# A change to a kernel

A Trainium2 kernel in raw Bass. Each change is traced through the code before it is run; then its result is given, and at the end why.

## The inputs

From the reference program:

~~~python
kernel_name = 'mk_gnn_ffn_d2_gnn_r32_ca5d2a'
~~~

The reference program's inputs, by name, type and shape:

~~~text
x: float32 [3125, 256]
src: int32 [50000]
dst: int32 [50000]
edge_weight: float32 [50000]
L0_gnn_weight: float32 [256, 256]
L0_ffn_router_w: float32 [8, 256]
L0_ffn_w1: float32 [8, 682, 256]
L0_ffn_w2: float32 [8, 256, 682]
L0_ffn_w3: float32 [8, 682, 256]
L1_gnn_W: float32 [256, 256]
L1_gnn_b: float32 [256]
L1_ffn_gamma: float32 [256]
L1_ffn_beta: float32 [256]
L1_ffn_Wr: float32 [256, 8]
L1_ffn_br: float32 [8]
L1_ffn_W1: float32 [8, 256, 512]
L1_ffn_b1: float32 [8, 512]
L1_ffn_W2: float32 [8, 512, 256]
L1_ffn_b2: float32 [8, 256]
~~~

## The kernel

This version passes the check below. Parts that the changes do not touch are left out, as marked.

~~~python
import concourse.bass as bass
from concourse import mybir
from contextlib import ExitStack
FP32 = mybir.dt.float32
FP16 = mybir.dt.float16
BF16 = mybir.dt.bfloat16
I32 = mybir.dt.int32
U16 = mybir.dt.uint16
ALU = mybir.AluOpType
ACT = mybir.ActivationFunctionType
AX = mybir.AxisListType
P = 128
NODES, C = 3125, 256
EDGES = 50000
NT = 26
FULL = NODES // P
REST = NODES - FULL * P
ROWS = NT * P
NB = FULL + 1
EC = 392
PADKEY = NT * P
CHUNKS = 392
PAIRS = CHUNKS + NB - 1
RANK_AT = 6
GU = 16
HT = PAIRS // GU
BEHIND = 3
RING = 36
GS = 8
XB = 98
W2_EARLY = 6
CP = 152
SLOTS = P * CHUNKS
MID = 1600
SU = 4
DU = 14
E8 = 8
H0 = 682
H0C = 6
H0R = H0 - 5 * P
H1 = 512
TT = 56
TP = 4
XS = [2, 4]
XC = C + 8
LAG = 5
LATE = 2
FT = NT // TP
TR = NT - FT * TP
DIRECT = 24
PRE = 56
GP = (EC - PRE) // TT
EPS = 1e-5
BIG = 3.0e38
HALF = H0 // 2
CLAMPED = "table() limits the offsets to those of the last tile or expert before they are stored"
class Chain:
    def __init__(self, eng, sem):
        self.eng, self.sem, self.n, self.i, self.per, self.start = eng, sem, 0, None, 0, 0
    def __call__(self, ins, wait=True):
        ins.then_inc(self.sem, 1)
        self.n += 1
        if wait:
            self.sync()
    def at(self):
        if self.i is None:
            return self.n
        return self.i * self.per + (self.start + self.n)
    def sync(self, lag=0):
        self.eng.wait_ge(self.sem, self.at() - lag)
    def loop(self, count, per, body, lo=0, at_block=False):
        if lo == 0:
            body(0)
            lo = 1
        entry = self.n
        with (whole_block if at_block else plain_loop)(self.eng, lo, count) as i:
            self.n, self.i, self.per, self.start = 0, i, per, entry - lo * per
            body(i)
            assert self.n == per, (self.n, per)
            self.i, self.n = None, entry + (count - lo) * per
def after(eng, sem, value):
    if isinstance(value, int) and value <= 0:
        return
    eng.wait_ge(sem, value)
def whole_block(eng, lo, count):
    return eng.bass.Fori(lo, count, engines=bass.OrderedEngineSet([eng.engine]), head_slot={eng.engine: 0})
def turns(eng, count, body, peel=1, at_block=False):
    for i in range(peel):
        body(i)
    with (whole_block if at_block else plain_loop)(eng, peel, count) as i:
        body(i)
def plain_loop(eng, lo, count):
    return eng.Fori(lo, count)
def gnn_moe_program(nc, x_in, src, dst, edge_weight, w_gnn0, router0, w13_0, w2_0,
                    w_gnn1, b_gnn1, gamma, beta, wr1, br1, w1_1, b1_1, w2_1, b2_1, out):
    ctx = ExitStack()
    with ctx:
        def sb(name, shape, dt=FP32):
            return ctx.enter_context(nc.sbuf_tensor(name, shape, dt))
        def sem(name):
            return ctx.enter_context(nc.semaphore(name))
        def dram(name, shape):
            return nc.dram_tensor(name, shape, FP32, kind="Internal").ap()
        support_t = dram("support_t", (ROWS, C))
        u1_t = dram("u1_t", (ROWS, C))
        u2_t = dram("u2_t", (ROWS, C))
        xn_t = [dram("xn0_t", (ROWS, C)), dram("xn1_t", (ROWS, XC))]
        y_t = dram("y_t", (TT * P, C))
        acc_t = dram("acc_t", (ROWS, C))
        sorted_t = [dram("sorted0_t", (SLOTS, 3)), dram("sorted1_t", (SLOTS + EC, 2))]
        tables = [support_t, u1_t, u2_t]
        X = sb("X", [P, NT * C])
        A = sb("A", [P, NT * C])
        W = sb("W", [P, 34112])
        S = sb("S", [P, 6 * C])
        iota_f = sb("iota_f", [P, P])
        ident = sb("ident", [P, P])
        below = sb("below", [P, P])
        ones = sb("ones", [P, P])
        iota_h = sb("iota_h", [P, PAIRS], FP16)
        pcol = sb("pcol", [P, 1])
        low_s = [sb("low0", [P, PAIRS]), sb("low1", [P, PAIRS])]
        idx_s = [sb("idx0", [P, CHUNKS], I32), sb("idx1", [P, CHUNKS], I32)]
        wgt_s = sb("wgt_s", [P, PAIRS])
        goff_sb = sb("goff_sb", [97, PAIRS + 4], U16)
        goff = [goff_sb[0:1, :], goff_sb[32:33, :]]
        ring_at = [goff_sb[64:65, 0:PAIRS], goff_sb[96:97, 0:PAIRS]]
        due_sb = sb("due_sb", [33, PAIRS], U16)
        due = [due_sb[0:1, :], due_sb[32:33, :]]
        bucket_of = sb("bucket_of", [P, PAIRS], FP16)
        chunk_of = sb("chunk_of", [P, PAIRS], FP16)
        consts = sb("consts", [P, 7])
        block_rows, tail, spare_row = consts[:, 0:4], consts[:, 4:6], consts[:, 6:7]
        dinv = sb("dinv", [P, NT])
        dinv2 = sb("dinv2", [P, NT])
        mv = sb("mv", [P, NT, 2])
        rstd = sb("rstd", [P, NT])
        stats = S[:, 0:NT // 2 * 6].rearrange("p (t n) -> p t n", n=6)
        small = sb("small", [P, 192])
        x3 = X[:, :].rearrange("p (t c) -> p t c", c=C)
        a3 = A[:, :].rearrange("p (t c) -> p t c", c=C)
        ps = ctx.enter_context(nc.psum_tensor("ps", [P, 8, 512], FP32))
        def slots(area, at):
            return area[:, at:at + TP * C].rearrange("p (s c) -> p s c", s=TP)
        ot = slots(S, 0)
        exp_out = slots(S, 0)
        def earr(k):
            return X[:, k * EC:(k + 1) * EC]
        key_f, val_f, oth_f, wh_f, wm_f, wl_f, lane_f, chunk_f, pos_f, t1_f, t2_f = [earr(k) for k in range(11)]
        key_i, oth_i, t1_i, t2_i = [earr(k).bitcast(I32) for k in range(11, 15)]
        w_f = earr(15)
        assert 16 * EC <= NT * C
        words0 = X[:, 11 * EC:11 * EC + 3 * CP].rearrange("p (t w) -> p t w", w=3)
        back0 = X[:, 0:3 * CHUNKS].rearrange("p (t w) -> p t w", w=3)
        behind0 = X[0:NB - 1, 6 * EC:6 * EC + PAIRS]
        HOP0 = E8 * 2 * 2 * H0
        kept = W[:, HOP0 + RING * C + 4 * P:HOP0 + RING * C + 4 * P + 4 * EC]
        words1 = kept[:, 0:2 * EC].rearrange("p (t w) -> p t w", w=2)
        place1 = kept[:, 2 * EC:3 * EC].bitcast(I32)
        key1 = kept[:, 3 * EC:4 * EC]
        ta1, tb1, pos1 = [S[:, k * EC:(k + 1) * EC] for k in range(3)]
        behind1 = S[0:NB - 1, 0:PAIRS]
        oc = A[:, 0:SU * CHUNKS // 2].bitcast(BF16).rearrange("p (s n) -> p s n", s=SU)
        LO = SU * CHUNKS // 2
        Lh = A[:, LO:LO + SU * 2 * 64].bitcast(FP16).rearrange("p (s k n) -> p s k n", s=SU, k=2)
        LB = LO + SU * 2 * 64
        Lb = A[:, LB:LB + SU * 4 * 64].bitcast(BF16).rearrange("p (s k n) -> p s k n", s=SU, k=4)
        low_oh = S[:, 0:DU * 64].bitcast(BF16).rearrange("p (s n) -> p s n", s=DU)
        tile_oh = S[:, DU * 64:DU * 64 + DU * NT // 2].bitcast(BF16).rearrange("p (s n) -> p s n", s=DU)
        ZW = CHUNKS // 4
        zero = A[:, NT * C - ZW:NT * C]
        W13N = 2 * 2 * H0
        W2N = H0C * C
        W13 = W[:, 0:E8 * W13N]
        W2 = W[:, E8 * W13N:E8 * (W13N + W2N)]
        wg0 = S[:, TP * C:TP * C + 2 * C].rearrange("p (k n) -> p k n", k=2)
        rwT = sb("rwT", [P, 2, E8])
        x0 = W[:, E8 * (W13N + W2N) - NT * C:E8 * (W13N + W2N)].rearrange("p (t c) -> p t c", c=C)
        assert NT * C <= E8 * W2N
        in_bucket = W13[:, 0:NB * EC].rearrange("p (b t) -> p b t", b=NB)
        runs = W13[:, NB * EC:2 * NB * EC].rearrange("p (b t) -> p b t", b=NB)
        o = 0
        def wslice(n):
            nonlocal o
            o += n
            return W[:, o - n:o]
        W1b = wslice(E8 * 2 * H1)
        W2b = wslice(E8 * 4 * C)
        b1b = wslice(E8 * H1)
        b2b = wslice(E8 * C)
        wgT = wslice(2 * C).rearrange("p (k n) -> p k n", k=2)
        bg = wslice(C)
        gamT = wslice(2)
        betT = wslice(2)
        wr_s = wslice(2 * E8).rearrange("p (k n) -> p k n", k=2)
        br_s = wslice(E8)
        HOP1 = o
        rows1 = wslice(RING * C)
        oh1 = wslice(4 * P)
        rows0 = W[:, HOP0:HOP0 + RING * C]
        oh0 = W[:, HOP0 + RING * C:HOP0 + RING * C + 4 * P]
        hop_base = (HOP0, HOP1, HOP1)
        hop_rows = [r.rearrange("p (g c) -> p g c", g=RING) for r in (rows0, rows1, rows1)]
        hop_oh = [r.rearrange("p (g c) -> p g c", g=4) for r in (oh0, oh1, oh1)]
        def spread_space(area, at):
            takes = area[:, at:at + 4 * PAIRS].rearrange("p (k j) -> p k j", k=4)
            turned = area[:, at + 4 * PAIRS:at + 4 * PAIRS + 8 * P].rearrange("p (n k l) -> p n k l", n=2, k=4)
            return takes, turned
        spread_in = [spread_space(X, 1664), spread_space(W, 0)]
        key_c = [X[:, 4352:4352 + CHUNKS], S[:, 512:512 + CHUNKS]]
        wgt_c = X[:, 4744:4744 + CHUNKS]
        PA = 3072 + 2 * H0
        passed = [A[:, k * C:(k + 1) * C] for k in range(NT // 2)]
        U1_PARTS = ((0, NT // 2), (NT // 2, FT * TP), (FT * TP, NT))
        def all_tiles(area, at):
            return area[:, at:at + NT * C].rearrange("p (t c) -> p t c", c=C)
        assert 2 * TP * C + NT * C <= RING * C
        xn = [slots(A, PA), all_tiles(rows0, 0), a3, all_tiles(rows1, RING * C - NT * C)]
        u1 = all_tiles(rows1, 0)
        xT = [slots(A, PA + TP * C), slots(A, TP * C), slots(rows1, TP * C), slots(A, TP * C)]
        inv_lane = [A[:, k * NB * 64:(k + 1) * NB * 64].bitcast(FP16).rearrange("p (t n) -> p t n", t=NB) for k in range(2)]
        INV = P
        inv_tile = [S[:, INV + k * NB * TT // 2:INV + (k + 1) * NB * TT // 2].bitcast(FP16).rearrange("p (t n) -> p t n", t=NB)
                    for k in range(2)]
        xs = [[A[:, k * C:(k + 1) * C] for k in range(2)], [X[:, k * XC:(k + 1) * XC] for k in range(4)]]
        fT = A[:, 512:512 + C]
        sil = A[:, 768:768 + H0]
        hh = A[:, 1450:1450 + H0]
        hT = A[:, 2132:2132 + H0C * P]
        ys = [A[:, 2900:2900 + 2 * C].rearrange("p (s c) -> p s c", s=2),
              X[:, 4 * XC:4 * XC + 4 * C].rearrange("p (s c) -> p s c", s=4)]
        yg = A[:, 0:2 * TP * C].rearrange("p (s k c) -> p s k c", s=TP, k=2)
        keptA = A[:, 3412:3412 + 4 * EC]
        words1A = keptA[:, 0:2 * EC].rearrange("p (t w) -> p t w", w=2)
        place1A = keptA[:, 2 * EC:3 * EC].bitcast(I32)
        key1A = keptA[:, 3 * EC:4 * EC]
        back1 = A[:, 5000:5000 + 2 * CHUNKS].rearrange("p (t w) -> p t w", w=2)
        R = 5100
        lg = A[:, R:R + NT * E8].rearrange("p (t e) -> p t e", e=E8)
        pr = A[:, R + 208:R + 416].rearrange("p (t e) -> p t e", e=E8)
        ta = A[:, R + 416:R + 624].rearrange("p (t e) -> p t e", e=E8)
        tb = A[:, R + 624:R + 832].rearrange("p (t e) -> p t e", e=E8)
        MS = A[:, R + 832:R + 832 + 2 * NT * E8].rearrange("p (e c) -> p e c", e=E8)
        v1 = A[:, R + 1248:R + 1248 + NT]
        v2 = A[:, R + 1274:R + 1274 + NT]
        v3 = A[:, R + 1300:R + 1300 + NT]
        fpos = A[:, R + 1326:R + 1326 + 2 * NT]
        ft1 = A[:, R + 1378:R + 1378 + 2 * NT]
        ft2 = A[:, R + 1430:R + 1430 + 2 * NT]
        run = A[:, TP * C:TP * C + 2 * NT * E8]
# ... lines 251 to 268 left out
        dve_step = sem("dve_step")
# ... lines 270 to 309 left out
        sort_ready = [sem(f"sort{k}_ready") for k in range(2)]
        proj = [{n: sem(f"proj{k}_{n}") for n in ("xn", "tr", "xt", "mm", "ev")} for k in range(4)]
        support_out = [sem(f"support_out{s}") for s in range(2)]
        routed = sem("routed")
# ... lines 314 to 328 left out
        NI = NT // 2
        def tile(ap3, t):
            if isinstance(t, int):
                return ap3[:, t, :]
            return ap3[:, bass.ds(t, 1), :].rearrange("p a c -> p (a c)")
        def col(ap2, t):
            return ap2[:, bass.ds(t, 1)] if not isinstance(t, int) else ap2[:, t:t + 1]
        def stores_of(h):
            return 16 * (FT + (1 if h < TR // 2 else 0))
        ON_DVE, ON_PE, ON_SP = (mybir.EngineType.DVE,), (mybir.EngineType.PE,), (mybir.EngineType.SP,)
        def in_registers(engine, row, lo, n, most):
            part = row[0:1, lo:lo + n] if isinstance(lo, int) else row[0:1, bass.ds(lo, n)]
            _, regs = nc.values_load_multi_w_load_instructions(part, engines=engine, min_val=0, max_val=most,
                                                              skip_runtime_bounds_check_because=CLAMPED)
            return regs
        def dues_in_registers(engine, row, lo):
            part = row[0:1, lo:lo + 8] if isinstance(lo, int) else row[0:1, bass.ds(lo, 8)]
            _, regs = nc.values_load_multi_w_load_instructions(part, engines=engine, min_val=1, max_val=CHUNKS)
            return regs
        def placed_in(columns, g):
            return sum(16 for c in range(columns) if c // 4 % 4 == g)
        @block.sync
        def _(sp):
            def load_x(to):
                for half in range(2):
                    part = slice(half * NI * C, (half + 1) * NI * C)
                    sp.dma_start(to[:, part], x_in[:, part]).then_inc(x_half_loaded[half], 16)
# ... lines 356 to 365 left out
            def store_tiles(table, from_slots, ready, done):
                rows = table.rearrange("(t p) c -> p t c", p=P)[:, :, 0:C]
                def turn(i, halves=2):
                    for h in range(halves):
                        q = TP * i + 2 * h
                        sp.wait_ge(ready, q + 2)
                        sp.nop(nofuse=True)
                        sp.dma_start(rows[:, q:q + 2, :] if isinstance(q, int) else rows[:, bass.ds(q, 2), :],
                                     from_slots[:, 2 * h:2 * h + 2, :]).then_inc(done[h], 16)
                turns(sp, FT, turn)
                turn(FT, TR // 2)
            store_tiles(support_t, ot, proj[0]["ev"], support_out)
            def store_halves(m, k):
                rows = xn_t[m].rearrange("(t p) c -> p t c", p=P)[:, :, 0:C]
                for h in range(2):
                    sp.wait_ge(proj[k]["xn"], NI * (h + 1))
                    sp.dma_start(rows[:, h * NI:(h + 1) * NI, :], xn[k][:, h * NI:(h + 1) * NI, :]).then_inc(xn_stored[m][h], 16)
            sp.wait_ge(ranked[0], 1)
# ... lines 384 to 394 left out
            def pairs(h, lo, hi):
                def turn(i):
                    come = dues_in_registers(ON_SP, due[min(h, 1)], 8 * i)
                    for g in range(8):
                        sp.wait_ge(arrived[h], come[g])
                        sp.sem_inc(pair_ready[h], 1)
                if hi - lo == 1:
                    turn(lo)
                else:
                    with sp.Fori(lo, hi) as i:
                        turn(i)
            sp.wait_ge(chunks_ready, 1)
            pairs(0, 0, 1)
            sp.wait_ge(hops_mm[0], 1)
            load_x(X)
            pairs(0, 1, PAIRS // 8)
            sp.wait_ge(hops_added[0], PAIRS)
            sp.wait_ge(ranked[1], 1)
            sp.wait_ge(relu_added, 2)
            sp.dma_start(keptA, kept).then_inc(kept_loaded, 16)
            store_halves(0, 1)
            yr = y_t.rearrange("(t p) c -> t p c", p=P)
            def store_y(q, s):
                sp.wait_ge(ffn[0]["ys"], q + 1)
                sp.nop(nofuse=True)
                row = yr[q, :, :] if isinstance(q, int) else yr[bass.ds(q, 1), :, :].rearrange("t p c -> (t p) c")
                sp.dma_start(row, ys[0][:, s, :]).then_inc(ys_stored[s], 16)
            with sp.Fori(0, TT // 2) as i:
                for s in range(2):
                    store_y(2 * i + s, s)
            for g in range(4):
                sp.wait_ge(placed[1][g], placed_in(EC, g))
            sp.dma_start(back1, sorted_t[1][0:SLOTS, :].rearrange("(p n) w -> p n w", p=P)).then_inc(placed_back[1], 16)
            sp.wait_ge(ffn[0]["y"], TT)
            sp.dma_start(wgT, w_gnn1.rearrange("p (k n) -> p k n", k=2)).then_inc(gnn1_loaded, 16)
            sp.dma_start(bg, b_gnn1.rearrange("(a n) -> a n", a=1).to_broadcast([P, C])).then_inc(gnn1_loaded, 16)
            for k in range(2):
                sp.dma_start(gamT[:, k:k + 1], gamma[k * P:(k + 1) * P].rearrange("(p a) -> p a", a=1)).then_inc(gnn1_loaded, 16)
                sp.dma_start(betT[:, k:k + 1], beta[k * P:(k + 1) * P].rearrange("(p a) -> p a", a=1)).then_inc(gnn1_loaded, 16)
            sp.dma_start(wr_s, wr1.rearrange("(k p) e -> p k e", p=P)).then_inc(gnn1_loaded, 16)
            sp.dma_start(br_s, br1.rearrange("(a n) -> a n", a=1).to_broadcast([P, E8])).then_inc(gnn1_loaded, 16)
            for h in (1, 2):
                rows = tables[h].rearrange("(t p) c -> p t c", p=P)
                if h == 1:
                    for n, (lo, hi) in enumerate(U1_PARTS):
                        sp.wait_ge(hop_start[1], n + 1)
                        sp.dma_start(rows[:, lo:hi, :], u1[:, lo:hi, :]).then_inc(hop_table[1], 16)
                else:
                    sp.wait_ge(hops_added[1], PAIRS)
                    for half in range(2):
                        sp.dma_start(rows[:, half * NI:(half + 1) * NI, :], a3[:, half * NI:(half + 1) * NI, :]).then_inc(hop_table[2], 16)
                if h == 1:
                    W1v = W1b.rearrange("p (e k n) -> p e k n", e=E8, k=2)
                    W2v = W2b.rearrange("p (e k n) -> p e k n", e=E8, k=4)
                    sp.wait_ge(chunks_ready, 2)
                    pairs(1, 0, 1)
                    sp.wait_ge(hops_mm[1], 1)
                    for e in range(E8):
                        pairs(1, 5 * e + 1, 5 * e + 6)
                        sp.dma_start(W1v[:, e], w1_1[e].rearrange("(k p) n -> p k n", p=P)).then_inc(ffn1_loaded, 16)
                        sp.dma_start(W2v[:, e], w2_1[e].rearrange("(k p) n -> p k n", p=P)).then_inc(ffn1_loaded, 16)
                    sp.dma_start(b1b, b1_1.rearrange("(a e) n -> a (e n)", a=1).to_broadcast([P, E8 * H1])).then_inc(ffn1_loaded, 16)
                    sp.dma_start(b2b, b2_1.rearrange("(a e) n -> a (e n)", a=1).to_broadcast([P, E8 * C])).then_inc(ffn1_loaded, 16)
                    pairs(1, 5 * E8 + 1, PAIRS // 8)
                else:
                    pairs(2, 0, PAIRS // 8)
            acc_rows = acc_t.rearrange("(t p) c -> p t c", p=P)
            for half in range(2):
                sp.wait_ge(residual_ready, half + 1)
                sp.dma_start(acc_rows[:, half * NI:(half + 1) * NI, :], x3[:, half * NI:(half + 1) * NI, :]).then_inc(residual_stored, 16)
            store_halves(1, 3)
            sp.wait_ge(gates_ready, 1)
            sp.dma_start(xn_t[1].rearrange("(t p) c -> p t c", p=P)[:, :, C:XC], tb).then_inc(gates_stored, 16)
            sp.wait_ge(y_scattered, 16 * TT)
            flat_out = out.rearrange("r c -> (r c)").rearrange("(a n) -> a n", a=P)
            flat_acc = acc_t[0:NODES, :].rearrange("r c -> (r c)").rearrange("(a n) -> a n", a=P)
            sp.dma_start(flat_out, flat_acc).then_inc(out_done, 16)
            sp.wait_ge(out_done, 16)
            sp.wait_ge(sorted_zeroed, 32)
            for s in range(2):
                sp.wait_ge(support_out[s], stores_of(s))
                sp.wait_ge(ys_stored[s], 16 * TT // 2)
                for m in range(2):
                    sp.wait_ge(xn_stored[m][s], 16)
            sp.wait_ge(hop_table[1], 16 * len(U1_PARTS))
            sp.wait_ge(hop_table[2], 32)
        @block.gpsimd
        def _(pool):
            pool.iota(iota_f[:, :], [[1, P]], base=0, channel_multiplier=0, allow_small_or_imprecise_dtypes=True).then_inc(pool_step, 1)
            pool.iota(iota_h[:, :], [[1, PAIRS]], base=0, channel_multiplier=0, allow_small_or_imprecise_dtypes=True).then_inc(pool_step, 1)
            pool.iota(pcol[:, :], [[0, 1]], base=0, channel_multiplier=1, allow_small_or_imprecise_dtypes=True).then_inc(pool_step, 1)
            def hop(h):
                rows, edges = hop_rows[h], idx_s[0 if h == 0 else 1]
                for c in range(CHUNKS):
                    if c % 2 == 0:
                        after(pool, arrived[h], c + 2 - GS)
                        after(pool, hops_mm[h], c + 1 - RING + NB)
                    pool.indirect_dma_start(rows[:, c % RING, :], None, tables[h],
                                            bass.IndirectOffsetOnAxis(ap=edges[:, c:c + 1], axis=0)
                                            ).then_inc(row_gathered[c % GS], 16)
            def place(k, places, words, lo, hi):
                for c in range(lo, hi):
                    if c % 4 == 0:
                        after(pool, placed[k][c // 4 % 4], 64 * (c // 16))
                    pool.indirect_dma_start(sorted_t[k], bass.IndirectOffsetOnAxis(ap=places[:, c:c + 1], axis=0),
                                            words[:, c, :], None).then_inc(placed[k][c // 4 % 4], 16)
            def mixture_rows(m):
                pool.wait_ge(token_ready, m + 1)
                for h in range(2):
                    pool.wait_ge(xn_stored[m][h], 16)
                def rows_of_tile(q):
                    pool.indirect_dma_start(xs[m][q % XS[m]], None, xn_t[m],
                                            bass.IndirectOffsetOnAxis(ap=token_of[:, q:q + 1], axis=0)
                                            ).then_inc(xs_loaded[m][q % XS[m]], 16)
                def scatter(q):
                    pool.wait_ge(ffn[1]["ys"], q + 1)
                    after(pool, y_scattered, 16 * q)
                    pool.indirect_dma_start(acc_t, bass.IndirectOffsetOnAxis(ap=token_of[:, q:q + 1], axis=0),
                                            ys[1][:, q % XS[1], :], None, compute_op=ALU.add).then_inc(y_scattered, 16)
                if m == 0:
                    for q in range(TT):
                        after(pool, ffn[0]["tx"], q - 1)
                        rows_of_tile(q)
                        place(1, place1A, words1A, PRE + GP * q, PRE + GP * (q + 1))
                else:
                    pool.wait_ge(gates_stored, 16)
                    pool.wait_ge(residual_stored, 32)
                    for q in range(TT + LAG):
                        if q < TT:
                            after(pool, ffn[1]["tx"], q + 1 - XS[1])
                            after(pool, ffn[1]["gate"], q + 1 - XS[1])
                            rows_of_tile(q)
                        if q >= LAG:
                            scatter(q - LAG)
            def gather_y():
                for s in range(2):
                    pool.wait_ge(ys_stored[s], 16 * TT // 2)
                for t in range(NT):
                    after(pool, comb_used, t + 1 - TP)
                    for k in range(2):
                        pool.indirect_dma_start(yg[:, t % TP, k, :], None, y_t,
                                                bass.IndirectOffsetOnAxis(ap=gath_i[:, k, t:t + 1], axis=0)
                                                ).then_inc(y_gathered[t % TP], 16)
            pool.wait_ge(sorted_zeroed, 32)
            pool.wait_ge(ranked[0], 1)
            place(0, t2_i, words0, 0, CP)
            for s in range(2):
                pool.wait_ge(support_out[s], stores_of(s))
            pool.wait_ge(sort_ready[0], 1)
            hop(0)
            pool.wait_ge(ranked[1], 1)
            place(1, place1, words1, 0, DIRECT)
            pool.wait_ge(kept_loaded, 16)
            place(1, place1A, words1A, DIRECT, PRE)
            mixture_rows(0)
            gather_y()
            pool.wait_ge(sort_ready[1], 1)
            pool.wait_ge(hop_table[1], 16 * len(U1_PARTS))
            hop(1)
            pool.wait_ge(hop_table[2], 32)
            hop(2)
            mixture_rows(1)
        @block.tensor
        def _(pe):
            def project(k, rhs, n):
                sm = proj[k]
                def product(q, s):
                    pe.wait_ge(sm["xt"], q + 1)
                    after(pe, sm["ev"], q - (TP - 1))
                    for b in range(2):
                        last = nc.tensor.matmul(ps[:, TP + s, 0:n], xT[k][:, s, b * P:(b + 1) * P], rhs[:, b, :],
                                                start=(b == 0), stop=(b == 1))
                    last.then_inc(sm["mm"], 1)
                def turn(i, tiles=TP):
                    for s in range(tiles):
                        q = TP * i + s
                        if k == 0:
                            pe.wait_ge(sm["xn"], q + 1)
                        after(pe, sm["xt"], q - (TP - 1))
                        for b in range(2):
                            last = nc.tensor.transpose(ps[:, s, b * P:(b + 1) * P], xn[k][:, s if k == 0 else q, b * P:(b + 1) * P], ident[:, :])
                        last.then_inc(sm["tr"], 1)
                    if not (isinstance(i, int) and i == 0):
                        for s in range(TP):
                            product(TP * (i - 1) + s, s)
                if k == 0:
                    turns(pe, FT, turn, peel=2)
                else:
                    pe.wait_ge(hops_added[2], PAIRS)
                    for i in range(FT):
                        turn(i)
                turn(FT, TR)
                for s in range(TR):
                    product(TP * FT + s, s)
            def route(k, rhs):
                sm = proj[k]
                def product(q):
                    pe.wait_ge(sm["xt"], q + 1)
                    for b in range(2):
                        last = nc.tensor.matmul(ps[:, TP, q * E8:(q + 1) * E8], xT[k][:, q % TP, b * P:(b + 1) * P], rhs[:, b, :],
                                                start=(b == 0), stop=(b == 1))
                    last.then_inc(sm["mm"], 1)
                for q in range(NT + LATE):
                    if q < NT:
                        pe.wait_ge(sm["xn"], q + 1)
                        after(pe, sm["xt"], q - (TP - 1))
                        for b in range(2):
                            last = nc.tensor.transpose(ps[:, q % TP, b * P:(b + 1) * P], xn[k][:, q, b * P:(b + 1) * P], ident[:, :])
                        last.then_inc(sm["tr"], 1)
                    if q >= LATE:
                        product(q - LATE)
            def prefix(k, n):
                pe.wait_ge(small_mm_in, k)
                nc.tensor.matmul(ps[:, 7, 0:n], below[:, :], cnt[:, 0:n], start=True, stop=True)
                nc.tensor.matmul(ps[:, 7, 32:32 + n], ones[:, :], cnt[:, 0:n], start=True, stop=True).then_inc(small_mm_out, 1)
            def buckets_behind(k, below_t):
                pe.wait_ge(small_mm_in, k)
                nc.tensor.matmul(ps[:, 7, 64:64 + PAIRS], ones[0:NB - 1, :], below_t, start=True, stop=True).then_inc(small_mm_out, 1)
            def spread(k):
                takes, turned = spread_in[k]
                parts = (key_c[0], wgt_c) if k == 0 else (key_c[1],)
                pe.wait_ge(chunks_ready, k + 1)
                for n, part in enumerate(parts):
                    for b in range(4):
                        last = nc.tensor.transpose(ps[0:XB, 5 + n, b * P:(b + 1) * P], part[:, b * XB:(b + 1) * XB], ident[:, :])
                    last.then_inc(turned_chunks, 1)
                pe.wait_ge(takes_ready, k + 1)
                for n in range(len(parts)):
                    pe.wait_ge(turned_copied, 2 * k + n + 1)
                    for b in range(4):
                        last = nc.tensor.matmul(ps[:, (4, 7)[n], 0:PAIRS], turned[0:XB, n, b, :], takes[0:XB, b, :],
                                                start=(b == 0), stop=(b == 3))
                    last.then_inc(spread_mm, 1)
            def invert(m):
                for k in range(2):
                    pe.wait_ge(token_onehots, 2 * m + k + 1)
                    for t in range(NB):
                        last = nc.tensor.matmul(ps[:, 6, 0:TT], inv_lane[k][:, t, :], inv_tile[k][:, t, :],
                                                start=(k == 0 and t == 0), stop=(k == 1 and t == NB - 1), skip_group_check=True)
                    last.then_inc(token_mm, 1)
            pe.wait_ge(const_ready, 3)
            prefix(1, NB)
            buckets_behind(2, behind0)
            pe.wait_ge(wg0_loaded, 32)
            pe.wait_ge(ends_taken, 1)
            project(0, wg0, C)
            pe.wait_ge(proj[0]["ev"], NT)
            def sort_columns(i):
                for s in range(SU):
                    q = SU * i + s
                    pe.wait_ge(sort_onehot, q + 1)
                    pe.wait_ge(sort_weighted, q + 1)
                    start = isinstance(i, int) and s == 0
                    for j in range(5):
                        piece = Lh[:, s, j, :] if j < 2 else Lb[:, s, j - 1, :]
                        last = nc.tensor.matmul(ps[:, j, 0:CHUNKS], piece, oc[:, s, :],
                                                start=start, stop=not start, skip_group_check=True)
                    last.then_inc(sort_mm, 1)
            def hop(h):
                k, oh = min(h, 1), hop_oh[h]
                def turn(i):
                    for g in range(GU):
                        q = GU * i + g
                        if g % 16 == 0:
                            at = in_registers(ON_PE, ring_at[k], q, 16, (RING - 1) * C)
                        pe.wait_ge(pair_ready[h], q + 1)
                        pe.wait_ge(hops_oh[h], q + 1)
                        after(pe, hops_added[h], q - 3)
                        nc.tensor.matmul(ps[:, g % 4, 0:C], oh[:, g % 4, :], W[:, bass.ds(at[g % 16] + hop_base[h], C)],
                                         start=True, stop=True).then_inc(hops_mm[h], 1)
                if h == 0:
                    turns(pe, RANK_AT, turn)
                    prefix(3, NB)
                    turn(RANK_AT)
                    buckets_behind(4, behind1)
                    with pe.Fori(RANK_AT + 1, HT) as i:
                        turn(i)
                else:
                    turns(pe, HT, turn)
            def mixture(m):
                sm = ffn[m]
                nj = H0C if m == 0 else 4
                def rows_of(j):
                    return H0R if (m == 0 and j == 5) else P
                def turn_x(q, s, i):
                    pe.wait_ge(xs_loaded[m][s], i * 16 + 16)
                    for b in range(2):
                        last = nc.tensor.transpose(ps[:, 6, b * P:(b + 1) * P], xs[m][s][:, b * P:(b + 1) * P], ident[:, :])
                    last.then_inc(sm["tx"], 1)
                def turn_h(q):
                    pe.wait_ge(sm["hh"], q + 1)
                    for j in range(nj):
                        n = rows_of(j)
                        last = nc.tensor.transpose(ps[0:n, 4 + j // 4, (j % 4) * P:(j % 4 + 1) * P], hh[:, j * P:j * P + n], ident[:, :])
                    last.then_inc(sm["th"], 1)
                def up(q, e):
                    pe.wait_ge(sm["fT"], q + 1)
                    if m == 0:
                        for part in range(4):
                            for b in range(2):
                                at = b * 2 * H0 + part * HALF
                                last = nc.tensor.matmul(ps[:, part, 0:HALF], fT[:, b * P:(b + 1) * P],
                                                        W13[:, bass.ds(e * W13N + at, HALF)], start=(b == 0), stop=(b == 1))
                        last.then_inc(sm["h"], 1)
                    else:
                        for b in range(2):
                            last = nc.tensor.matmul(ps[:, 0, :], fT[:, b * P:(b + 1) * P],
                                                    W1b[:, bass.ds(e * (2 * H1) + b * H1, H1)], start=(b == 0), stop=(b == 1))
                        last.then_inc(sm["h"], 1)
                def down(q, e, count=None):
                    pe.wait_ge(sm["hT"], q + 1)
                    after(pe, sm["ys"], q)
                    w, n_w = (W2, W2N) if m == 0 else (W2b, 4 * C)
                    if count is not None:
                        pe.wait_ge(counted_onehot, count + 1)
                        for j in range(DU):
                            nc.tensor.matmul(ps[:, 7, C:C + NT], low_oh[:, j, :], tile_oh[:, j, :],
                                             start=(j == 0), stop=(j == DU - 1))
                    for j in range(nj):
                        n = rows_of(j)
                        last = nc.tensor.matmul(ps[:, 7, 0:C], hT[0:n, j * P:(j + 1) * P],
                                                w[0:n, bass.ds(e * n_w + j * C, C)], start=(j == 0), stop=(j == nj - 1))
                    last.then_inc(sm["y"], 1)
                def expert(q):
                    return in_registers(ON_PE, eoff, q, 1, E8 - 1)[0]
                def turn(i, last=False):
                    for s in range(XS[m]):
                        q = XS[m] * i + s
                        first = isinstance(i, int) and i == 0 and s == 0
                        if not first:
                            turn_h(q - 1)
                        up(q, expert(q))
                        if not (last and s == XS[m] - 1):
                            turn_x(q + 1, (s + 1) % XS[m], i + (s + 1) // XS[m])
                        if not first:
                            down(q - 1, expert(q - 1), i - 1 if m == 0 and s == 0 else None)
                turn_x(0, 0, 0)
                turns(pe, TT // XS[m] - 1, turn)
                turn(TT // XS[m] - 1, last=True)
                turn_h(TT - 1)
                down(TT - 1, expert(TT - 1), TT // 2 - 1 if m == 0 else None)
            turns(pe, (EC - CP) // SU, sort_columns)
            spread(0)
            hop(0)
            route(1, rwT)
            prefix(5, E8)
            invert(0)
            pe.wait_ge(routed, 1)
            pe.wait_ge(weights_loaded, 2 * 16 * E8)
            mixture(0)
            spread(1)
            hop(1)
            hop(2)
            pe.wait_ge(gnn1_loaded, 16 * 8)
            project(2, wgT, C)
            route(3, wr_s)
            prefix(6, E8)
            invert(1)
            pe.wait_ge(routed, 2)
            pe.wait_ge(ffn1_loaded, 16 * (2 * E8 + 2))
            mixture(1)
        @block.scalar
        def _(act):
            AF = nc.scalar.activation
            def evacuation(q, s, n):
                act.wait_ge(proj[0]["mm"], q + 1)
                after(act, support_out[s // 2], n * 16)
                AF(ot[:, s, :], ps[:, TP + s, 0:C], ACT.Copy).then_inc(proj[0]["ev"], 1)
            def exps(q, s, n):
                act.wait_ge(proj[2]["ev"], q + 1)
                after(act, act_step, q - (TP - 1))
                AF(exp_out[:, s, :], tile(a3, q), ACT.Exp, bias=col(rstd, q), accum_out=col(dinv2, q)).then_inc(act_step, 1)
            def project(k, evacuate=None):
                late = 2
                sm = proj[k]
                def turn(i, tiles=TP):
                    for s in range(tiles):
                        q = TP * i + s
                        act.wait_ge(sm["tr"], q + 1)
                        after(act, sm["mm"], q - (TP - 1))
                        AF(xT[k][:, s, :], ps[:, s, 0:C], ACT.Copy).then_inc(sm["xt"], 1)
                    if evacuate and not (isinstance(i, int) and i < late):
                        for s in range(TP):
                            evacuate(TP * (i - late) + s, s, i - late)
                turns(act, FT, turn, peel=3)
                turn(FT, TR)
                if evacuate:
                    for i in range(FT + 1 - late, FT + 1):
                        for s in range(TP if i < FT else TR):
                            evacuate(TP * i + s, s, i)
            def route(k, second_root):
                sm = proj[k]
                for q in range(NT):
                    if q == NI - 1:
                        root(second_root, NI, NT)
                    act.wait_ge(sm["tr"], q + 1)
                    after(act, sm["mm"], q - (TP - 1))
                    if k == 3:
                        scale_shift(xT[k][:, q % TP, :], ps[:, q % TP, 0:C]).then_inc(sm["xt"], 1)
                    else:
                        AF(xT[k][:, q % TP, :], ps[:, q % TP, 0:C], ACT.Copy).then_inc(sm["xt"], 1)
            def scale_shift(out_ap, in_ap):
                for b in range(2):
                    last = AF(out_ap[:, b * P:(b + 1) * P], in_ap[:, b * P:(b + 1) * P], ACT.Identity,
                              scale=gamT[:, b:b + 1], bias=betT[:, b:b + 1])
                return last
            def root(k, lo, hi):
                part = rstd[:, lo:hi]
                act.wait_ge(dve_to_act, k)
                AF(part, part, ACT.Sqrt).then_inc(act_to_dve, 1)
# ... lines 805 to 816 left out
            def support():
                sm = proj[0]
                for step in range(NT + 8):
                    if step < NT:
# ... lines 821 to 837 left out
            def weigh(i):
                for s in range(SU):
                    q = SU * i + s
                    act.wait_ge(sort_onehot_plain, q + 1)
                    after(act, sort_mm, q - SU + 1)
                    for j, part in enumerate((wh_f, wm_f, wl_f)):
                        last = AF(Lb[:, s, 1 + j, :], Lb[:, s, 0, :], ACT.Copy, scale=col(part, q + CP))
                    last.then_inc(sort_weighted, 1)
            turns(act, (EC - CP) // SU, weigh)
            def copy_turned(k):
                for n in range(2 - k):
                    act.wait_ge(turned_chunks, 2 * k + n + 1)
                    AF(spread_in[k][1][0:XB, n, :, :].rearrange("p k l -> p (k l)"), ps[0:XB, 5 + n, :], ACT.Copy).then_inc(turned_copied, 1)
            def report(h):
                def turn(i):
                    for g in range(GS):
                        act.wait_ge(row_gathered[g], i * 16 + (16 * (CHUNKS // GS) * h + 16))
                        act.sem_inc(arrived[h], 1)
                turns(act, CHUNKS // GS, turn)
            def mixture(m):
                sm = ffn[m]
                def transposed_x(q):
                    act.wait_ge(sm["tx"], q + 1)
                    if m == 1:
                        scale_shift(fT, ps[:, 6, 0:C]).then_inc(sm["fT"], 1)
                    else:
                        AF(fT, ps[:, 6, 0:C], ACT.Copy).then_inc(sm["fT"], 1)
                def transposed_h(q):
                    act.wait_ge(sm["th"], q + 1)
                    if m == 0:
                        AF(hT[:, 0:512], ps[:, 4, :], ACT.Copy)
                        AF(hT[:, 512:640], ps[:, 5, 0:P], ACT.Copy)
                        AF(hT[0:H0R, 640:768], ps[0:H0R, 5, P:2 * P], ACT.Copy).then_inc(sm["hT"], 1)
                    else:
                        AF(hT[:, 0:512], ps[:, 4, :], ACT.Copy).then_inc(sm["hT"], 1)
                def nonlinear(q):
                    if m == 0:
                        act.wait_ge(sm["h"], q + 1)
                        for part in range(2):
                            AF(sil[:, part * HALF:(part + 1) * HALF], ps[:, part, 0:HALF], ACT.Silu).then_inc(sm["act"], 1)
                    else:
                        act.wait_ge(sm["bias"], q + 1)
                        AF(hh[:, 0:H1], sil[:, 0:H1], ACT.Gelu).then_inc(sm["hh"], 1)
# ... lines 881 to 892 left out
                turns(act, TT // 2 - 1, turn)
                turn(TT // 2 - 1, last=True)
                transposed_h(TT - 1)
            def load_w2(e):
                act.dma_start(W2[:, e * W2N:(e + 1) * W2N], w2_0[:, e * W2N:(e + 1) * W2N]).then_inc(weights_loaded, 16)
# ... lines 898 to 930 left out
        def _(dve):
            V = nc.vector
            ch = Chain(dve, dve_step)
            loop = ch.loop
            MID_TURN = -(-NI // TP)
            def tile_stats(lo, hi, xv=x3):
                for t in range(lo, hi):
                    ch(V.bn_stats(stats[:, t - lo, :], xv[:, t, :]), wait=False)
                ch.sync()
                for t in range(lo, hi):
                    ch(V.bn_aggr(mv[:, t, :], stats[:, t - lo, :]), wait=False)
                ch.sync()
            def half_stats(half, xv=x3):
                tile_stats(NI * half, NI * (half + 1), xv)
            def part_root(lo, hi):
                V.tensor_scalar(rstd[:, lo:hi], mv[:, lo:hi, 1], EPS, None, ALU.add).then_inc(dve_to_act, 1)
            def half_root(half):
                part_root(half * NI, (half + 1) * NI)
            def half_normalised(half, root_number, k):
                part = slice(half * NI, (half + 1) * NI)
                dve.wait_ge(act_to_dve, root_number)
                ch(V.reciprocal(rstd[:, part], rstd[:, part]))
                for t in range(half * NI, (half + 1) * NI):
                    normalise(t, xn[k][:, t, :], rstd).then_inc(proj[k]["xn"], 1)
            def normalise(t, out_ap, scale, xv=x3):
                return V.tensor_scalar(out_ap, tile(xv, t), mv_mean(t), col(scale, t), ALU.subtract, ALU.mult)
            def mv_mean(t):
                return mv[:, bass.ds(t, 1), 0:1].rearrange("p a b -> p (a b)") if not isinstance(t, int) else mv[:, t, 0:1]
            ch(V.memset(small[:, :], 0.0))
            ch(V.memset(small[:, 186:187], EPS), wait=False)
            ch(V.memset(zero, 0.0))
            V.memset(ones[:, :], 1.0).then_inc(const_ready, 1)
            dve.wait_ge(pool_step, 3)
            V.tensor_scalar(ident[:, :], iota_f[:, :], pcol[:, :], None, ALU.is_equal).then_inc(const_ready, 1)
            V.tensor_scalar(below[:, :], iota_f[:, :], pcol[:, :], None, ALU.is_gt).then_inc(const_ready, 1)
            for b in range(4):
                ch(V.tensor_scalar(block_rows[:, b:b + 1], pcol[:, :], float(XB * b), None, ALU.add), wait=False)
# ... lines 968 to 980 left out
            def offsets_begin(below_t):
                ch(V.tensor_copy(i1[:, 0:NB], incl[:, 0:NB]))
                ch(V.tensor_scalar(i2[:, 0:NB], i1[:, 0:NB], 7, None, ALU.arith_shift_right))
                ch(V.tensor_tensor(padn[:, 0:NB], i2[:, 0:NB], iota_f[:, 0:NB], ALU.add))
                ch(V.tensor_tensor(padn[0:NB, 0:NB], padn[0:NB, 0:NB], ident[0:NB, 0:NB], ALU.mult))
                ch(V.tensor_reduce(small[0:NB, 188:189], padn[0:NB, 0:NB], AX.X, ALU.add))
                V.tensor_scalar(below_t, iota_h[0:NB - 1, :], -1.0, small[0:NB - 1, 188:189], ALU.add, ALU.is_ge).then_inc(small_mm_in, 1)
            def table(starts, count, n, width, ends):
                ch(V.memset(count, 0.0))
                for b in range(n):
                    ch(V.scalar_tensor_tensor(count, starts, incl[0:1, b:b + 1], count, ALU.is_ge, ALU.add))
                ch(V.tensor_scalar(count, count, float(ends), float(width), ALU.min, ALU.mult))
            def split_key(key, low_out, tile_out, tile_i, shift=None):
                ch(V.tensor_scalar(tile_i, key, 7, None, ALU.arith_shift_right), wait=False)
                ch(V.tensor_copy(low_out, key) if shift is None else V.tensor_scalar(low_out, key, shift, None, ALU.add))
                ch(V.tensor_copy(tile_out, tile_i))
            def running(b, key, bucket, first, oh_t, scan_t, pos):
                ch(V.tensor_scalar(oh_t, key, bucket, None, ALU.is_equal))
                ch(V.tensor_tensor_scan(scan_t, oh_t, oh_t, first, ALU.add, ALU.max))
                ch(V.tensor_tensor(scan_t, oh_t, scan_t, ALU.mult))
                ch(V.tensor_tensor(pos, pos, scan_t, ALU.add))
            def buckets_taken(k):
                V.tensor_copy(bucket_of[:, :], ps[:, 7, 64:64 + PAIRS]).then_inc(ends_taken, 1)
                dve.wait_ge(ends_taken, k + 1)
                ch(V.scalar_tensor_tensor(chunk_of[:, :], bucket_of[:, :], -1.0, iota_h[:, :], ALU.mult, ALU.add))
# ... lines 1006 to 1017 left out
            def takes(k):
                for b in range(4):
                    ch(V.tensor_scalar(spread_in[k][0][:, b, :], chunk_of[:, :], block_rows[:, b:b + 1], None, ALU.is_equal), wait=(b == 3))
                dve.sem_inc(takes_ready, 1)
            def lows(k):
                dve.wait_ge(spread_mm, 2 * k + 1)
                ch(V.scalar_tensor_tensor(low_s[k][:, :], bucket_of[:, :], -float(P), ps[:, 4, 0:PAIRS], ALU.mult, ALU.add))
                if k == 0:
                    dve.wait_ge(spread_mm, 2)
                    ch(V.tensor_copy(wgt_s[:, :], ps[:, 7, 0:PAIRS]))
# ... lines 1028 to 1030 left out
            def count_along(b):
                ch(V.tensor_tensor_scan(runs[:, b, :], in_bucket[:, b, :], in_bucket[:, b, :], 0.0, ALU.add, ALU.max), wait=False)
# ... lines 1033 to 1096 left out
            def hop(h):
                e = 0 if h == 0 else 1
                oh = hop_oh[h]
                def onehot(q, g):
                    after(dve, hops_mm[h], q - 3)
                    if h == 0:
                        ins = V.tensor_scalar(oh[:, g % 4, :], iota_f[:, :], col(low_s[e], q), col(wgt_s, q), ALU.is_equal, ALU.mult)
                    else:
                        ins = V.tensor_scalar(oh[:, g % 4, :], iota_f[:, :], col(low_s[e], q), None, ALU.is_equal)
                    ins.then_inc(hops_oh[h], 1)
# ... lines 1107 to 1116 left out
                def offsets_of(n):
                    return in_registers(ON_DVE, goff[e], n, GU, (NB - 1) * (C if e == 0 else 1))
# ... lines 1119 to 1128 left out
                if h == 0:
                    turn(0, {9: second_words})
                    loop(RANK_AT, 5, lambda i: turn(i, {3 * n: second_count(n) for n in range(5)}), lo=1, at_block=True)
                    turn(RANK_AT, {0: second_counted, 8: second_ends})
                    loop(RANK_AT + 14, 8, lambda i: turn(i, {2: second_rank(0), 10: second_rank(1)}), lo=RANK_AT + 1,
                         at_block=True)
                    turn(RANK_AT + 14, {2: second_places, 6: second_offsets})
                    with whole_block(dve, RANK_AT + 15, HT) as i:
                        turn(i)
                else:
                    turns(dve, HT, turn, at_block=True)
                offs = in_registers(ON_DVE, goff[e], PAIRS, BEHIND, (NB - 1) * (C if e == 0 else 1))
                for n in range(BEHIND):
                    add(PAIRS - BEHIND + n, (PAIRS - BEHIND + n) % GU, offs[n])
                dve.wait_ge(hops_added[h], PAIRS)
            def second_words(i):
                dve.wait_ge(edges_loaded[1], 32)
                ch(V.tensor_copy(words1[:, :, 1], ta1.bitcast(I32)), wait=False)
                split_key(place1, words1[:, :, 0], key1, pos1.bitcast(I32))
            def second_count(n):
                def count(i):
                    b = 5 * i - 5 + n
                    ch(V.tensor_scalar(tb1, key1, iota_f[:, bass.ds(b, 1)], None, ALU.is_equal, ALU.add,
                                       accum_out=cnt[:, bass.ds(b, 1)]))
                return count
            def second_counted(i):
                V.memset(pos1, 0.0).then_inc(small_mm_in, 1)
            def second_ends(i):
                dve.wait_ge(small_mm_out, 3)
                padded_ends(NB, 0)
                offsets_begin(behind1)
            def second_rank(n):
                def rank(i):
                    dve.wait_ge(small_mm_out, 4)
                    b = 2 * i - 2 * (RANK_AT + 1) + n
                    running(b, key1, iota_f[:, bass.ds(b, 1)], init[:, bass.ds(b, 1)], ta1, tb1, pos1)
                return rank
# ... lines 1166 to 1174 left out
            def second_offsets(i):
                buckets_taken(1)
                pair_tables(1, 32)
            hop(0)
            def relu_half(half):
                dve.wait_ge(x_half_loaded[half], 32)
                part = slice(half * NI * C, (half + 1) * NI * C)
                V.scalar_tensor_tensor(X[:, part], A[:, part], 0.0, X[:, part], ALU.max, ALU.add).then_inc(relu_added, 1)
                dve.wait_ge(relu_added, half + 1)
            def routed_logits(k):
                dve.wait_ge(proj[k]["mm"], NT)
                got = ps[:, TP, 0:NT * E8].rearrange("p (t e) -> p t e", e=E8)
                if k == 1:
                    ch(V.tensor_copy(lg, got))
                else:
                    ch(V.tensor_tensor(lg, got, br_s.rearrange("p (a e) -> p a e", a=1).to_broadcast([P, NT, E8]), ALU.add))
            def bc(v):
                return v.rearrange("p (t a) -> p t a", a=1).to_broadcast([P, NT, E8])
# ... lines 1193 to 1237 left out
                    def spread(cols, n):
                        return cols.rearrange("p (t a) -> p t a", a=1).to_broadcast([P, NB, n])
# ... lines 1240 to 1301 left out
                def count(i, half):
                    for j in range(half * DU // 2, (half + 1) * DU // 2):
                        c = bass.ds(i * DU + j, 1)
                        V.tensor_scalar(low_oh[:, j, :], iota_f[:, :], low1A[:, c], None, ALU.is_equal)
                        ins = V.tensor_scalar(tile_oh[:, j, :], iota_f[:, 0:NT], key1A[:, c], None, ALU.is_equal)
                    if half:
                        ins.then_inc(counted_onehot, 1)
# ... lines 1309 to 1339 left out
                def turn(i, tiles=TP):
                    for s in range(tiles):
                        t = TP * i + s
                        dve.wait_ge(y_gathered[s], i * 32 + 32)
                        ch(V.scalar_tensor_tensor(tile(x3, t), yg[:, s, 0, :], col(gate[:, 0, :], t), tile(x3, t), ALU.mult, ALU.add))
                        V.scalar_tensor_tensor(tile(x3, t), yg[:, s, 1, :], col(gate[:, 1, :], t), tile(x3, t), ALU.mult, ALU.add).then_inc(comb_used, 1)
                def messages(n, lo, hi):
                    dve.wait_ge(act_to_dve, 5 + n)
                    ch(V.reciprocal(rstd[:, lo:hi], rstd[:, lo:hi]))
                    ch(V.tensor_tensor(cnt[:, lo:hi], rstd[:, lo:hi], dinv[:, lo:hi], ALU.mult))
                    for t in range(lo, hi):
                        ins = normalise(t, u1[:, t, :], cnt)
                    ins.then_inc(hop_start[1], 1)
# ... lines 1353 to 1390 left out
            def take_logits(t, s):
                dve.wait_ge(proj[2]["mm"], t + 1)
                ch(V.tensor_tensor(tile(a3, t), ps[:, TP + s, 0:C], bg, ALU.add))
                V.tensor_reduce(col(rstd, t), tile(a3, t), AX.X, ALU.max, negate=True).then_inc(proj[2]["ev"], 1)
            dve.wait_ge(gnn1_loaded, 16 * 8)
            for t in range(NT):
                take_logits(t, t % TP)
            dve.wait_ge(proj[2]["ev"], NT)
            dve.wait_ge(log_sum_ready, 1)
            ch(V.tensor_tensor(cnt, rstd[:, :], dinv2[:, :], ALU.subtract))
            def residual_half(half):
                for t in range(half * NI, (half + 1) * NI):
                    ch(V.scalar_tensor_tensor(tile(x3, t), tile(a3, t), col(cnt, t), tile(x3, t), ALU.add, ALU.add), wait=False)
                ch.sync()
                dve.sem_inc(residual_ready, 1)
# ... lines 1406 to 1422 left out
_OUT = ((3125, 256), 'float32')
def kernel(**inputs):
# ... lines 1425 to 1429 left out
    def by_partition(a):
        blocks = a.reshape(a.shape[0] // P, P, a.shape[1])
        return blocks.transpose(1, 0, 2).reshape(P, -1)
    def edges(name, rest):
        a = given[name]
        return _np.concatenate([a, _np.full(P * EC - EDGES, rest, a.dtype)]).reshape(P, EC)
# ... lines 1436 to 1456 left out
    for name, a in laid.items():
        a = _np.ascontiguousarray(a)
        arrays[f"in_{name}_dram"] = a
        args[name] = nc.dram_tensor(f"in_{name}_dram", a.shape, _mybir.dt.from_np(a.dtype), kind="ExternalInput").ap()
    out = nc.dram_tensor("out_dram", _OUT[0], _mybir.dt.from_np(_np.dtype(_OUT[1])), kind="ExternalOutput").ap()
# ... lines 1462 to 1469 left out
~~~

## The check

Each version is built for the chip and then run in the instruction-level simulator with its race detector on. The run must end, and the outputs must be finite and agree with the reference within bounds. A version can fail by a data race, a semaphore race, a deadlock, NaN or inf, wrong values, a read of memory that it has not written, or a refusal by the build. The simulator fills memory that was never written with NaN and refuses most reads of bytes that still belong to an earlier tile.

## Change 1, to the kernel above

~~~diff
--- before.py
+++ after.py
@@ -47,6 +47,7 @@
 LATE = 2
 FT = NT // TP
 TR = NT - FT * TP
+FILL = {1: 56, 3: 68}
 DIRECT = 24
 PRE = 56
 GP = (EC - PRE) // TT
@@ -594,6 +595,8 @@
                         last = nc.tensor.matmul(ps[:, TP, q * E8:(q + 1) * E8], xT[k][:, q % TP, b * P:(b + 1) * P], rhs[:, b, :],
                                                 start=(b == 0), stop=(b == 1))
                     last.then_inc(sm["mm"], 1)
+                for n in range(FILL[k]):
+                    nc.tensor.matmul(ps[:, 6, 0:P], below[:, :], ones[:, :], start=True, stop=True)
                 for q in range(NT + LATE):
                     if q < NT:
                         pe.wait_ge(sm["xn"], q + 1)
~~~

### Trace

1. Hunks in order.
 - Constants: `FILL = {1: 56, 3: 68}`, a Python dict; no memory is touched.
 - PE `route(k, rhs)`: 56 matmuls (k=1) or 68 (k=3) into `ps[:, 6, 0:P]`, i.e. bank 6, columns 0..127, all partitions. They read `below` and `ones`. No wait or increment is added, and they stand before the loop whose first act is `pe.wait_ge(sm["xn"], q + 1)`.

2. Keys and operands. The calls are `route(1, rwT)` and `route(3, wr_s)`, so both keys exist. `below` and `ones` are [128,128] fp32 SBUF tensors of their own, written by DVE and counted by `const_ready`; PE passed `pe.wait_ge(const_ready, 3)` at its start. The output is 128 fp32 columns within one 2 KiB bank. Each matmul is its own group with start and stop, so it needs no earlier bits. All legal.

3. Does k=1 meet a pending reader of bank 6? PE's order before it is `sort_columns` (banks 0..4), `spread(0)`, `hop(0)` (banks `g % 4`, 0..3). `spread(0)` transposes into `ps[0:XB, 5 + n, ...]`, so n=1 fills bank 6, and ACT's `copy_turned` reads it and increments `turned_copied`. PE then runs `pe.wait_ge(turned_copied, 2 * k + n + 1)` = 2 before its n=1 matmuls, so ACT has finished bank 6 before `hop(0)`. The older bank 6 user, `project(0)`, is closed by `pe.wait_ge(proj[0]["ev"], NT)`. The later writer `invert(0)` is also PE and opens its group with start, so the filler's contents do not add to it. Among printed users k=1 closes.

4. What does k=3 meet? The preceding PE call is `project(2, wgT, C)`. Its products go to `ps[:, TP + s, 0:n]` with TP=4: s=0..3 means banks 4, 5, 6, 7. Bank 6 belongs to tiles q with q%4 = 2: 2, 6, ..., 22. The reader is DVE: `take_logits(t, t % TP)` does `dve.wait_ge(proj[2]["mm"], t + 1)` and then `V.tensor_tensor(tile(a3, t), ps[:, TP + s, 0:C], bg, ALU.add)`, and the increment of `proj[2]["ev"]` follows on the reduce.

5. PE trips for project(2), FT=6, TR=2.
 - First: turn(0) only transposes; turn(1) issues products 0..3 with `after(pe, sm["ev"], q - (TP - 1))` at or below 0, so no wait.
 - Middle: product 14 into bank 6 needs ev >= 11, so tile 10, the last in bank 6, has been read. Correct reuse.
 - Last: turn(6, TR) transposes tiles 24 and 25, then products 20..23; product 22 writes bank 6 (ev >= 19). Then product(24) needs ev >= 21 and product(25) needs ev >= 22. ev = 22 covers tiles 0..21 only.

6. Is tile 22's read ordered before the filler by something else? It needs ev >= 23. `project` ends after product(25); unlike project(0), no wait on `ev` reaching NT follows in the printed PE stream: `project(2, wgT, C)` is directly followed by `route(3, wr_s)`. The remaining waits are on `xt`; ACT copies tiles 24 and 25 for xt = 26 before its `evacuate` of 16..19 in that same turn (`late = 2`), so xt = 26 does not imply tile 22's read. Before the change, route(3) began with `pe.wait_ge(sm["xn"], 1)`, whose producer on DVE comes after its own `dve.wait_ge(proj[2]["ev"], NT)`. The filler stands ahead of that wait.

7. Timing. When ev reaches 22, DVE has just finished tile 21 and proceeds to tile 22 out of bank 6, columns 0..255. PE at that same value issues the two matmuls of product(25), then filler into bank 6, columns 0..127. A TensorE write and a VectorE read then meet in one bank on all quadrants. The Trainium skill's PSUM page says the hardware does not arbitrate this: it raises a collision error and the reader mostly gets wrong data. Besides the collision, the filler overwrites tile 22's logits if it arrives first.

8. The other bank 6 users around k=3: `mixture(0)`'s `turn_x` is closed by `pe.wait_ge(sm["fT"], q + 1)` in `up`. `spread(1)` has one part, bank 5 only. `invert(1)` follows on PE and restarts its group.

9. Weighing. k=1 is sound on printed lines. The k=3 filler has no order with DVE's read of tile 22 from `ps[:, 6, 0:C]`; that missing edge holds on every schedule. Wrong values could follow from it, but the unordered access itself comes first. The forecast is a data race on PSUM bank 6 between the filler matmul and `take_logits(22, 2)`.

Verdict before the run: it fails with a data race (chance of passing: 4 in 100).

### Result

The version failed with a data race.

~~~text
PsumBankConflict: PSUM bank conflict (core 0): PE WRITE(ps) and the earlier DVE READ(ps) both use PSUM bank 6, partitions 0-31, and nothing orders them: the earlier instruction is DVE instruction #5156 and engine PE is only synchronized with DVE instructions through #5155.
Prior Instruction I-18837 : DVE TensorTensor wait:S[proj2_mm]>=23 out=[dt.float32@A_set+5632:[[6656, 128], [1, 256]]] in=[dt.float32@ps_set+3072:[[4096, 128], [1, 256]], dt.float32@W_set+23040:[[34112, 128], [1, 256]]] op=AluOpType.add  update:S[dve_step]++1
Current Instruction I-12223 :  PE Matmult out=[dt.float32@ps_set+3072:[[4096, 128], [1, 128]]] in=[dt.float32@ones_set:[[128, 128], [1, 128]], dt.float32@below_set:[[128, 128], [1, 128]]] start_tensor_calc=True stop_tensor_calc=True tile_size=(128, 128) tile_position=(0, 0) 
~~~

## Trying a fix

Step 6 found it: the message's DVE TensorTensor, waiting for `proj2_mm` >= 23, is tile 22's logits read, #5156; PE's last wait covers DVE only through #5155. PE must wait for `proj[2]["ev"]` >= 23, `FT * TP - 1`, between `project(2, wgT, C)` and the filler.

~~~diff
--- before.py
+++ after.py
@@ -751,4 +751,5 @@
             pe.wait_ge(gnn1_loaded, 16 * 8)
             project(2, wgT, C)
+            pe.wait_ge(proj[2]["ev"], FT * TP - 1)
             route(3, wr_s)
             prefix(6, E8)
~~~

The 23rd `ev` increment sits on tile 22's reduce, behind its read of bank 6, and no later tile of `project(2)` uses that bank. The wait cannot deadlock: product 22 is issued before it, and DVE needs nothing from the filler. All 68 matmuls still precede the `xn` wait. The remaining risk is a reader of bank 6 in left-out lines; the run passed the k=1 filler, so that risk is small. Chance of passing: 94 in 100.

The patched version passed the check.

The run confirms that the check passes with `ev` >= 23 ahead of the filler; the patched version was not run on a chip. The patch cures the fault: the filler now comes after tile 22's read, and also after the reduce behind it, which does not read PSUM. It gives up the filler's overlap with DVE's work on tile 22, keeps all 56 and 68 matmuls, and leaves tiles 23 to 25 free to overlap. The k = 1 filler was not run alone.

## Why change 1 failed

The rule is on the Trainium skill's PSUM page: a TensorE write and a ScalarE or VectorE access of one bank and quadrant must be ordered, whatever columns they touch. Before the change, `pe.wait_ge(sm["xn"], q + 1)` likely gave the order; the k = 3 producer call is left out. The results could be wrong on a chip (not run): colliding readers mostly get wrong data, and the filler can overwrite logits in columns 0..127.

The trace in hindsight. The forecast was right. Steps 5 and 6 decided it: "ev = 22 covers tiles 0..21 only", then no wait before the filler. Step 3 is false in "`hop(0)` (banks `g % 4`, 0..3)": `prefix(3, NB)` and `buckets_behind(4, behind1)` there also write bank 7. Step 8 is false in "bank 5 only": `spread(1)` also writes bank 4 through `(4, 7)[n]`. None of these writes touches bank 6. Step 6 rests on left-out lines for the call that passes `evacuate` and for the k = 3 producer of `xn`. The patched version keeps the k = 1 filler with no added wait, which supports step 3's closing.

To carry over. When PE work is added ahead of a loop's first wait, recount what the last wait before it covers: a ring wait of q - (TP - 1) leaves the last tiles' PSUM reads unordered with a new write to their banks.
